# A change to a kernel

A Trainium2 kernel in raw Bass for eight cores. Each change is traced through the code before it is run; then its result is given, and at the end why.

## The inputs

From the reference program:

~~~python
kernel_name = 'mk_cond_seq_d1_seqx_r2_7b0f0c'
~~~

The reference program's inputs, by name, type and shape, before any split over the cores:

~~~text
x: float32 [2, 2048, 512]
cond_1024: float32 [2, 512]
L0_cond_ln1_w: float32 [512]
L0_cond_ln1_b: float32 [512]
L0_cond_ln2_w: float32 [512]
L0_cond_ln2_b: float32 [512]
L0_cond_ada_w: float32 [512, 3072]
L0_cond_ada_b: float32 [3072]
L0_cond_qkv_w: float32 [512, 1536]
L0_cond_qkv_b: float32 [1536]
L0_cond_proj_w: float32 [512, 512]
L0_cond_proj_b: float32 [512]
L0_cond_fc1_w: float32 [512, 2048]
L0_cond_fc1_b: float32 [2048]
L0_cond_fc2_w: float32 [2048, 512]
L0_cond_fc2_b: float32 [512]
~~~

## The kernel

This version passes the check below. Parts that the changes do not touch are left out, as marked.

~~~python
from contextlib import ExitStack
import numpy as np
import concourse.bass as bass
from concourse import mybir
F32 = mybir.dt.float32
F32R = mybir.dt.float32r
ALU = mybir.AluOpType
ACT = mybir.ActivationFunctionType
AX_X = mybir.AxisListType.X
NCORES = 8
P = 128
B, L, D = 2, 2048, 512
H, HD = 16, 32
FF = 4 * D
LN_EPS = 1e-5
KT = D // P
FT = FF // P
PER_ROW = NCORES // B
CH = L // PER_ROW
NCH = L // CH
TT = CH // P
HG = P // HD
NG = H // HG
NKT = L // P
SCALE = 1.0 / float(np.sqrt(np.float32(HD)))
NADA = 6
STACK = 3 * HD
PIECES = 3 * HG
C_COND, C_LN1W, C_LN1B, C_LN2W, C_LN2B = 0, 4, 8, 12, 16
C_ADAB = 20
C_QKVB = C_ADAB + NADA * KT
C_FC1B = C_QKVB + 3 * KT
N_COLS = C_FC1B + FT
OUT = []
for _c in range(NCH):
    OUT += [("k", _c, _g) for _g in range(NG)]
    if _c == 0:
        OUT += [("q", _c, _g) for _g in range(NG)]
    for _t in range(TT):
        OUT.append(("v", _c, _t))
        if _c in (1, 2):
            _piece = 2 * _c + _t // 2
            OUT.append((("part", "sum")[_t % 2], _c, _piece))
OUT.remove(("k", NCH - 1, 0))
OUT.insert(OUT.index(("v", NCH - 2, TT - 1)), ("k", NCH - 1, 0))
U = {item: u for u, item in enumerate(OUT)}
FIRST = [U[("k", c, 0)] for c in range(NCH)] + [len(OUT)]
KQ = [item for item in OUT if item[0] in "kq"]
NBANK = 3
NST = 4
FOUR_BANKS = 8
def slot(u):
    return u % (NBANK + 1) if u < FOUR_BANKS else u % NBANK
def turns_before(u):
    return [w for w in range(u) if slot(w) == slot(u)]
MXQ = HG * TT
MX = MXQ * NCH
AHEAD = 8
TURN_AT = NKT - 2
MX_COUNTS = (HG,) * TURN_AT + (2, AHEAD - 2)
RING = 4
LAG = 2
PAIRS, QUADS = NKT // 2, NKT // 4
LAST = NG - 1
EARLY = 4
def split_terms(a_hi, a_lo, b_hi, b_lo):
    return ((a_hi, b_hi), (a_hi, b_lo), (a_lo, b_hi))
def max_use(s, k):
    return (MX + 1) * s + k
def turn_use(s):
    return (MX + 1) * s + MX
MX_INSIDE = ((0,) * 11 + (2,), (2,) * 6 + (1, 1, 2, 1, 1, 2), (2,) * 13, (0, 0, 4, 4, 4, 4, 8))
def maxima_in_phase1(u):
    counts = [n for chunk in MX_INSIDE for n in chunk]
    at = sum(counts[:u])
    return [(m // MX, m % MX) for m in range(at, at + counts[u])]
HEADS = range(HG)
LAST_PAIRS = (0, 2, 4, 5)
LAST_PAIR_AT = {0: 4, 2: 8, 4: 12, 5: 16}
FIRST_DIRECT = 2
def paired(s, p):
    return s < LAST or p in LAST_PAIRS
def maxima_in_step(s, kt):
    if kt < TURN_AT:
        return [(s + 1, k) for k in range(AHEAD + sum(MX_COUNTS[:kt]), AHEAD + sum(MX_COUNTS[:kt + 1]))] if s + 1 < NG else []
    return [(s + 2, k) for k in range(sum(MX_COUNTS[TURN_AT:kt]), sum(MX_COUNTS[TURN_AT:kt + 1]))] if s + 2 < NG else []
def tile_at(c, pos):
    return pos - 2 if c == 0 else pos
def sum_units(s):
    return [(p, p % 2 == 1) for p in range(PAIRS)]
SUMS_AT = {p: 2 * p + 4 for p in range(PAIRS)}
DEN_AT, RECIP_AT, NORM_AT = 3, 6, 10
def pair_slot(s, p):
    return p % 4 if s < LAST else LAST_PAIRS.index(p)
def all_summed(s):
    return QUADS * (s + 1) if s < LAST else QUADS * LAST + 1
def overlay(nc, ctx, name, *layouts):
    made, size = {}, 0
    for layout in layouts:
        with ExitStack() as trial:
            for n, shape, dt in layout:
                made[n] = trial.enter_context(nc.sbuf_tensor(n, shape, dt))
        size = max(size, sum(int(np.prod(shape[1:])) for _, shape, _ in layout))
    ctx.enter_context(nc.sbuf_tensor(f"{name}_space", [P, size], F32))
    return made
def build(nc, ins, out):
    with ExitStack() as ctx:
        def sb(name, shape, dt=F32):
            return ctx.enter_context(nc.sbuf_tensor(name, shape, dt))
        def sem(name):
            return ctx.enter_context(nc.semaphore(name))
        k_dram = nc.dram_tensor("k_dram", [NG, NCH, P, 2, CH], F32)
        q_dram = nc.dram_tensor("q_dram", [NG, P, 2, CH], F32)
        rec_dram = nc.dram_tensor("rec_dram", [HG, CH], F32)
        ident = sb("ident", [P, P])
        pick4 = sb("pick4", [P, P])
        ones = sb("ones", [P, HD])
        minus_half = sb("minus_half", [P, 1])
        scrap = sb("scrap", [P, 2])
        cols = sb("cols", [P, N_COLS])
        expc, den, rden, silu = sb("expc", [P, KT]), sb("den", [P, KT]), sb("rden", [P, KT]), sb("silu", [P, KT])
        silu_rep = sb("silu_rep", [P, KT, HD])
        mod = sb("mod", [P, 4, KT])
        mod_t = sb("mod_t", [P, 2, KT])
        mod_w, mod_b = sb("mod_w", [P, 2, KT]), sb("mod_b", [P, 2, KT])
        mod_b_rep, qkv_b = sb("mod_b_rep", [P, KT, HD]), sb("qkv_b", [P, 3 * KT])
# ... lines 127 to 132 left out
        W = [P, KT, D]
# ... lines 134 to 160 left out
        ks, vs, qs = [r["ks0"], r["ks1"]], r["vs"], [r[f"qs{n}"] for n in range(3)]
# ... lines 162 to 164 left out
        ada = [r["ada0"], r["ada1"], r["ada2"], r["ada3"], r["ada2"], r["ada3"]]
        hT_hi, hT_lo = [r["hT_hi0"], r["hT_hi1"]], [r["hT_lo0"], r["hT_lo1"]]
        x_in, xn = [r["x_in0"], r["x_in1"]], [r["xn0"], r["xn1"]]
        st, part = [r[f"st{n}"] for n in range(NST)], r["part"]
        prob, pair = [r[f"prob{n}"] for n in range(RING)], [r[f"pair{n}"] for n in range(4)]
# ... lines 170 to 176 left out
        bank = [ctx.enter_context(nc.psum_tensor(f"bank{n}", [P, CH], F32)) for n in range(8)]
        mx_ps, ring_ps = bank[0:3], bank[3:6]
# ... lines 179 to 181 left out
        o_ps, den_ps = bank[6], bank[7]
# ... lines 183 to 186 left out
        ada_loaded = [sem(f"ada_loaded{n}") for n in range(NADA)]
# ... lines 188 to 194 left out
        ones_copied = sem("ones_copied")
        m_loaded = [sem(f"m_loaded{n}") for n in range(NG)]
        tail_loaded, wp_loaded, b2_loaded = sem("tail_loaded"), sem("wp_loaded"), sem("b2_loaded")
        w1_loaded = [sem(f"w1_loaded{n}") for n in range(4)]
        w2_loaded = [sem(f"w2_loaded{n}") for n in range(4)]
        out_stored = sem("out_stored")
        zeroed, pick_zeroed, consts_set, ident_done, ones_set = sem("zeroed"), sem("pick_zeroed"), sem("consts_set"), sem("ident_done"), sem("ones_set")
        expc_done, den_done, rden_done, silu_done, rep_done, pick_done = (sem(f"{n}_done") for n in ("expc", "den", "rden", "silu", "rep", "pick"))
        part_full, part_done, col_full, col_done = sem("part_full"), sem("part_done"), sem("col_full"), sem("col_done")
        mod_tmp, mod_done = sem("mod_tmp"), sem("mod_done")
        wk_hi_done, wk_lo_done, w_hi_done, w_lo_done = (sem(n) for n in ("wk_hi_done", "wk_lo_done", "w_hi_done", "w_lo_done"))
        b_rep_done, qkv_b_done = sem("b_rep_done"), sem("qkv_b_done")
        stats_done, mv_done, eps_done, rstd_done = sem("stats_done"), sem("mv_done"), sem("eps_done"), sem("rstd_done")
        xn_done, turned, hT_hi_done, hT_done = sem("xn_done"), sem("turned"), sem("hT_hi_done"), sem("hT_done")
        out_full, hi_done = sem("out_full"), sem("hi_done")
        out_free = [sem(f"out_free{n}") for n in range(NBANK + 1)]
        mx_full, mx_free, m16_done = sem("mx_full"), sem("mx_free"), sem("m16_done")
        s_full, exp_done, values_done, sums_done = sem("s_full"), sem("exp_done"), sem("values_done"), sem("sums_done")
        pool_pairs = sem("pool_pairs")
# ... lines 214 to 221 left out
        fc2_done, acc_full, b2_gated, x1_biased, out_done = (sem(n) for n in ("fc2_done", "acc_full", "b2_gated", "x1_biased", "out_done"))
        def freed(u):
            return out_free[slot(u)], len(turns_before(u)) + 1
        def stored(n):
            kind, c, g = KQ[n]
            if (kind, c, g) == ("k", NCH - 1, 0):
                return k_loaded[0][c], 16 * PIECES
            return (k_stored[g], 16 * (c + 1)) if kind == "k" else (q_stored[g], 16)
        def score_bank(n):
            m = n - HG * NKT * LAST
            return ring_ps[n % NBANK] if m < 0 else (ring_ps + mx_ps)[m % (2 * NBANK)]
        def f_bank(f):
            return bank[f - 2] if 2 <= f < EARLY else f_ps[f % 2]
        def last_in_bank(f):
            return f - EARLY if f < EARLY + 2 else f - 2
        def turn_bank(n):
            return tr_first[n] if n < TT else tr_ps[n % 2]
        def pair_added(s, p, j):
            before = sum(paired(a, b) for a in range(NG) for b in range(PAIRS) if (a, b) < (s, p))
            return pool_pairs, HG * before + j + 1
        def add_pair(engine, s, p, j):
            n = PAIRS * s + pair_slot(s, p) if s == LAST else PAIRS * s + p
            if j == 0 and n >= 4:
                engine.wait_ge(sums_done, (n - 4) // 2 + 1)
            engine.wait_ge(exp_done, HG * (NKT * s + 2 * p + 1) + j + 1)
            engine.tensor_tensor(pair[pair_slot(s, p)][:, j, :], prob[2 * p % RING][:, j, :], prob[(2 * p + 1) % RING][:, j, :],
                                 ALU.add).then_inc(pool_pairs, 1)
        x_v = ins["x"].rearrange("(t p) d -> p t d", p=P)
        out_v = out.rearrange("(t p) d -> p t d", p=P)
        block = ctx.enter_context(nc.Block())
        @block.sync
        def _(sp):
            def load_x(h):
                if h >= 2:
                    sp.wait_ge(xn_done, 2 * h - 2)
                sp.dma_start(x_in[h % 2][:, :, :], x_v[:, 2 * h:2 * h + 2, :]).then_inc(x_loaded[h % 2], 16)
            def load_ada(n):
                sp.dma_start(ada[n][:, :, :], ins["ada_w"][n].rearrange("(k p) n -> p k n", p=P)).then_inc(ada_loaded[n], 16)
            def load_wk(n):
                half = slice(2 * n, 2 * n + 2)
                sp.dma_start(w_raw[0][:, half, :], ins["qkv_w"].rearrange("(k p) n -> p k n", p=P)[:, half, D:2 * D]).then_inc(wk_loaded[n], 16)
            def stage_out(n, u):
                kind, c, g = KQ[n]
                sp.wait_ge(*freed(u))
                dst = k_dram[g, c, :, :, :] if kind == "k" else q_dram[g, :, :, :]
                sp.dma_start(dst, st[n % NST][:, :, :].bitcast(F32)).then_inc(stored(n)[0], 16)
            def stack_k(n, u):
                _, c, g = KQ[n]
                sp.wait_ge(hi_done, n + 1)
                for at, half in enumerate((0, 0, 1)):
                    if half:
                        sp.wait_ge(*freed(u))
                    for j in range(HG):
                        sp.dma_start(ks[g][at * HD:(at + 1) * HD, j, c * CH:(c + 1) * CH].bitcast(F32),
                                     st[n % NST][j * HD:(j + 1) * HD, half, :].bitcast(F32)).then_inc(k_loaded[g][c], 16)
            def load_k(g, c):
                sp.wait_ge(k_stored[g], 16 * (c + 1))
                for at, half in enumerate((0, 0, 1)):
                    sp.dma_start(ks[g % 2][at * HD:(at + 1) * HD, :, c * CH:(c + 1) * CH].bitcast(F32),
                                 k_dram[g, c, :, half, :].rearrange("(j p) t -> p j t", p=HD)).then_inc(k_loaded[g][c], 16)
            def load_q(g):
                sp.wait_ge(q_stored[g], 16)
                for at, half in enumerate((0, 1, 0)):
                    sp.dma_start(qs[g % 3][at * HD:(at + 1) * HD, :, :].bitcast(F32),
                                 q_dram[g, :, half, :].rearrange("(j p) t -> p j t", p=HD)).then_inc(q_loaded[g], 16)
            def store_max(s):
                sp.wait_ge(mx_free, turn_use(s) + 1)
                sp.dma_start(qs[s % 3][STACK:STACK + 1, :, :].bitcast(F32).rearrange("o j (q p) -> o (j q) p", p=P),
                             mrow[:, :].bitcast(F32)).then_inc(m_loaded[s], 16)
            def invert(s):
                sp.wait_ge(den_copied, s + 1)
                sp.dma_start(den_flat[:, :], rec[0:P:HD, :].rearrange("j (r q) -> j r q", r=HD)).then_inc(den_spread, 16)
                sp.wait_ge(rec_done, s + 1)
                sp.dma_start(rec_dram[:, :].rearrange("j (r q) -> (j r) q", r=HD), rec_flat[:, :]).then_inc(rec_stored, 16)
                sp.wait_ge(rec_stored, 16 * (s + 1))
                sp.dma_start(rec[:, :], rec_dram[:, None, :].to_broadcast([HG, HD, CH])).then_inc(rec_loaded, 16)
            sp.dma_start(cols[:, :], ins["cols"]).then_inc(cols_loaded, 16)
            load_x(0)
# ... lines 300 to 302 left out
            load_wk(1)
            load_ada(0)
            for n in (1, 2):
                at = (n - 1) * 2 * D
                sp.dma_start(w_raw[n][:, :, :], ins["qkv_w"].rearrange("(k p) n -> p k n", p=P)[:, :, at:at + D]).then_inc(w_loaded[n], 16)
            load_x(2)
            load_x(3)
            sp.wait_ge(consts_set, 2)
            for n in range(2):
                sp.dma_start(ks[0][STACK:STACK + 1, 2 * n:2 * n + 2, :].bitcast(F32).rearrange("o j (q p) -> o (j q) p", p=HD), ones[:, :]).then_inc(ones_set, 16)
            late = None
            for u, (kind, c, i) in enumerate(OUT):
                pos = u - FIRST[c]
                if (kind, c, i) == ("k", NCH - 1, 0):
                    stack_k(KQ.index((kind, c, i)), u)
                elif kind in "kq":
                    stage_out(KQ.index((kind, c, i)), u)
                if late:
                    late()
# ... lines 322 to 327 left out
                    load_q(pos - 1)
                if c + 2 < NCH and tile_at(c, pos) in (4, 8):
                    load_x(2 * (c + 2) + tile_at(c, pos) // 8)
                if c == 0 and pos == 9:
                    for n, piece in enumerate((2, 5)):
                        sp.dma_start(gates[:, n, :], ins["ada_b"][None, piece * D:(piece + 1) * D].to_broadcast([P, D])).then_inc(bc_loaded, 16)
                    sp.wait_ge(out_full, U[("q", 0, NG - 1)] + 1)
                    load_ada(2)
                    load_ada(3)
                if c == 1 and pos in (8, 11):
                    n = 4 + (pos == 11)
                    sp.wait_ge(out_full, U[("part", 1, n - 2)] + 1)
                    load_ada(n)
            sp.wait_ge(out_full, U[("k", NCH - 1, NG - 1)] + 1)
            load_k(1, 0)
            store_max(0)
            for c in range(1, NCH):
                load_k(1, c)
            sp.wait_ge(ones_set, 32)
            sp.dma_start(ks[1][STACK:STACK + 1, :, :].bitcast(F32), ks[0][STACK:STACK + 1, :, :].bitcast(F32)).then_inc(ones_copied, 16)
            for s in range(2):
                if s >= 1:
# ... lines 350 to 360 left out
            sp.dma_start(wp_raw[:, :, :], ins["proj_w"].rearrange("(k p) n -> p k n", p=P)).then_inc(wp_loaded, 16)
            sp.dma_start(bp_bc[:, :], ins["proj_b"][None, :].to_broadcast([P, D])).then_inc(tail_loaded, 16)
            sp.dma_start(xres[:, :, :], x_v[:, 0:TT, :]).then_inc(tail_loaded, 16)
            def load_w1(n):
                sp.dma_start(w1_raw[n][:, :, :], ins["fc1_w"].rearrange("(k p) n -> p k n", p=P)[:, :, n * D:(n + 1) * D]).then_inc(w1_loaded[n], 16)
            def load_w2(n):
                sp.dma_start(w2_raw[n][:, :, :], ins["fc2_w"].rearrange("(f p) n -> p f n", p=P)[:, 4 * n:4 * n + 4, :]).then_inc(w2_loaded[n], 16)
# ... lines 368 to 373 left out
            for n in range(1, 4):
                load_w1(n)
                load_w2(n)
                if n == 1:
                    sp.wait_ge(norm_done, LAST + TT)
                    sp.dma_start(b2_bc[:, :], ins["fc2_b"][None, :].to_broadcast([P, D])).then_inc(b2_loaded, 16)
            for k in range(TT):
                sp.wait_ge(out_done, k + 1)
# ... lines 382 to 384 left out
        def _(pool):
            nc.gpsimd.memset(ident[:, :], 0.0).then_inc(zeroed, 1)
            nc.gpsimd.memset(minus_half[:, :], -0.5).then_inc(consts_set, 1)
            pool.wait_ge(zeroed, 1)
            nc.gpsimd.affine_select(out=ident[:, :], in_=ident[:, :], compare_op=ALU.not_equal, fill=1.0, base=0,
                                    pattern=[[-1, P]], channel_multiplier=1).then_inc(ident_done, 1)
            nc.gpsimd.memset(ones[:, :], 1.0).then_inc(consts_set, 1)
            def rstds(n, slot):
                pool.wait_ge(eps_done, n + 1)
                nc.gpsimd.tensor_tensor(rstd[:, slot:slot + 1], var_eps[:, slot:slot + 1], minus_half[:, :], ALU.pow).then_inc(rstd_done, 1)
            pool.wait_ge(consts_set, 1)
            for n in range(NKT):
                rstds(n, n % TT)
            for s in range(NG):
                for p in range(PAIRS):
                    if paired(s, p):
                        for j in range(HG):
                            add_pair(pool, s, p, j)
            for k in range(TT):
                rstds(NKT + k, k)
        @block.tensor
        def _(pe):
            def row_parts(dst, vec, mat, sem_):
                for k in range(KT):
                    last = nc.tensor.matmul(dst[k * HD:(k + 1) * HD, :], vec[:, k, :], mat[:, k, :], start=True, stop=True)
                last.then_inc(sem_, 1)
            def partials(dst, n, sem_):
                pe.wait_ge(ada_loaded[n], 16)
                row_parts(dst, silu_rep, ada[n], sem_)
            def columns(dst, n, sem_):
                for m in range(KT):
                    last = nc.tensor.matmul(dst[:, m:m + 1], part[:, n % 2, m * P:(m + 1) * P], pick4[:, 0:1], start=True, stop=True)
                last.then_inc(sem_, 1)
            def transposes(n):
                pe.wait_ge(xn_done, n + 1)
                if n >= TT:
                    pe.wait_ge(hT_done, n - 1)
                for j in range(KT):
                    last = nc.tensor.transpose(turn_bank(n)[:, j, :], xn[n % 2][:, j * P:(j + 1) * P], ident[:, :])
                last.then_inc(turned, 1)
            def maximum(s, k):
# ... lines 426 to 428 left out
                if j == 0 and q == 0:
                    pe.wait_ge(k_loaded[s][c], 16 * PIECES if (s, c) == (0, NCH - 1) else 48)
                n = max_use(s, k)
                if n >= NBANK:
# ... lines 433 to 435 left out
                elif n == 2:
                    pe.wait_ge(*freed(FOUR_BANKS - 1))
                nc.tensor.matmul(mx_ps[n % NBANK][:, :], qs[s % 3][0:STACK, j, q * P:(q + 1) * P],
                                 ks[s % 2][0:STACK, j, c * CH:(c + 1) * CH], start=True, stop=True).then_inc(mx_full, 1)
            def turn_max(s):
                n = turn_use(s)
                pe.wait_ge(m16_done, s + 1)
                pe.wait_ge(mx_free, n - NBANK + 1)
                nc.tensor.transpose(mx_ps[n % NBANK][0:MXQ, 0:P], m16[:, :], ident[:, :]).then_inc(mx_full, 1)
            def output(u, halfway=None):
                kind, c, i = OUT[u]
                dst = out_ps[slot(u)]
                if turns_before(u):
                    pe.wait_ge(*freed(turns_before(u)[-1]))
                if kind == "part":
                    if i > 2:
                        pe.wait_ge(out_full, u)
                    partials(dst, i, out_full)
                elif kind == "sum":
                    pe.wait_ge(*freed(U[("part", c, i)]))
                    if i in (2, 5):
                        nc.tensor.matmul(dst[:, :], pick4[:, :], part[:, i % 2, :], start=True, stop=True).then_inc(out_full, 1)
                    else:
                        columns(dst, i, out_full)
                else:
                    if u == FIRST[c]:
                        pe.wait_ge(hT_done, TT * (c + 1))
                    if c == 0 and (kind, i) in (("q", 0), ("v", 0)):
                        pe.wait_ge(w_lo_done, "kqv".index(kind))
                    w = "kqv".index(kind)
                    inner = maxima_in_phase1(u)
                    first = 2 * KT if (1, 0) in inner else 0
                    given = n = 0
                    for k in range(KT):
# ... lines 470 to 476 left out
                        for lhs, rhs in terms:
                            last = nc.tensor.matmul(dst[:, :], lhs, rhs, start=(n == 0), stop=(n == 3 * KT - 1))
                            n += 1
                            if n == 3 * KT:
                                last.then_inc(out_full, 1)
                            if n == first:
                                turn_max(0)
# ... lines 484 to 491 left out
            def early_ada(at, n):
                if at >= 1:
                    pe.wait_ge(part_done, at)
                partials(mx_ps[0], n, part_full)
            def early_bias(at, n):
                pe.wait_ge(part_done, at)
                pe.wait_ge(b_rep_done, 1)
                if n >= 1:
                    pe.wait_ge(w_loaded[n], 16)
                row_parts(mx_ps[0], mod_b_rep, w_raw[n], part_full)
            def early_columns(at):
                pe.wait_ge(part_done, at + 1)
                if at in (1, 2):
                    pe.wait_ge(col_done, at)
                elif at >= 3:
                    pe.wait_ge(qkv_b_done, at - 2)
                columns(mx_ps[1], at, col_full)
            def keep_busy(count):
                for _ in range(count):
                    nc.tensor.matmul(ring_ps[0][:, 0:P], ident[:, :], ident[:, :], start=True, stop=True)
            pe.wait_ge(ident_done, 1)
            keep_busy(27)
            transposes(0)
            keep_busy(2)
            transposes(1)
            pe.wait_ge(rep_done, KT)
# ... lines 518 to 525 left out
            def first_terms(u, k):
                f = slice(u * P, (u + 1) * P)
                for n, (lhs, rhs) in enumerate(split_terms(w_hi[0][:, k, f], w_lo[0][:, k, f], hT_hi[0][:, k, :], hT_lo[0][:, k, :])):
                    last = nc.tensor.matmul(ring_ps[u][:, :], lhs, rhs, start=(k == 0 and n == 0), stop=(k == KT - 1 and n == 2))
                if k == KT - 1:
                    last.then_inc(out_full, 1)
            pe.wait_ge(hT_done, TT)
            for k in range(KT):
# ... lines 534 to 550 left out
            def score(s, kt, j):
# ... lines 552 to 557 left out
                elif n < NBANK:
                    for u in range(len(OUT) - NBANK, len(OUT)):
                        if u % NBANK == n:
                            pe.wait_ge(*freed(u))
                else:
                    pe.wait_ge(exp_done, n - NBANK + 1)
                nc.tensor.matmul(score_bank(n)[:, :], ks[s % 2][:, j, kt * P:(kt + 1) * P], qs[s % 3][:, j, :],
                                 start=True, stop=True).then_inc(s_full, 1)
            def values(s, kt):
                if kt == 0 and s >= 1:
                    pe.wait_ge(o_copied, s)
                pe.wait_ge(exp_done, HG * (NKT * s + kt + 1))
                for j in range(HG):
                    f = slice(s * P + j * HD, s * P + (j + 1) * HD)
                    last = nc.tensor.matmul(o_ps[j * HD:(j + 1) * HD, :], vs[:, kt, f], prob[kt % RING][:, j, :],
                                            start=(kt == 0), stop=(kt == NKT - 1))
                last.then_inc(values_done, 1)
            def key_sums(s, p, ends):
                if p == 0 and s >= 1:
                    pe.wait_ge(den_copied, s)
                pe.wait_ge(*pair_added(s, p, HG - 1))
                for j in range(HG):
                    last = nc.tensor.matmul(den_ps[j * HD:(j + 1) * HD, :], ones[:, :], pair[pair_slot(s, p)][:, j, :],
                                            start=(s < LAST and p == 0), stop=(s < LAST and (p, ends) == sum_units(s)[-1]))
                if ends:
                    last.then_inc(sums_done, 1)
            def direct_sums(kt):
                if kt == FIRST_DIRECT:
                    pe.wait_ge(den_copied, LAST)
                for j in range(HG):
                    last = nc.tensor.matmul(den_ps[j * HD:(j + 1) * HD, :], ones[:, :], prob[kt % RING][:, j, :],
                                            start=(kt == FIRST_DIRECT), stop=(kt == NKT - 1))
                if kt == NKT - 1:
                    last.then_inc(sums_done, 1)
            def values_last(kt):
                pe.wait_ge(exp_done, HG * (NKT * LAST + kt + 1))
                if not paired(LAST, kt // 2):
                    direct_sums(kt)
                values(LAST, kt)
            def narrow(s, kt):
# ... lines 598 to 612 left out
            def proj(k, g):
                tok = slice(k * P, (k + 1) * P)
                for n, (lhs, rhs) in enumerate(split_terms(a_hi[:, g, tok], a_lo[:, g, tok], wp_hi[:, g, :], wp_lo[:, g, :])):
                    last = nc.tensor.matmul(proj_ps[k][:, :], lhs, rhs, start=(g == 0 and n == 0), stop=(g == LAST and n == 2))
                return last
            for s in range(NG):
# ... lines 619 to 621 left out
                if s == 0:
                    pe.wait_ge(ones_set, 32)
                    pe.wait_ge(consts_set, 2)
                for kt in range(NKT):
# ... lines 626 to 643 left out
            def turn_den():
                pe.wait_ge(den_copied, NG)
                for q in range(TT):
                    last = nc.tensor.transpose(den_turn[:, q, :], rec[:, q * P:(q + 1) * P], ident[:, :])
                last.then_inc(den_turned, 1)
            def turn_rec():
                pe.wait_ge(rec_spread, 1)
                for q in range(TT):
                    last = nc.tensor.transpose(rec_ps[:, q * P:(q + 1) * P], rec[:, q * P:(q + 1) * P], ident[:, :])
                last.then_inc(rec_turned, 1)
            def proj_last(k):
                pe.wait_ge(a_lo_done, LAST + k + 1)
                proj(k, LAST).then_inc(proj_full, 1)
            def turn_m(k):
                pe.wait_ge(xm_done, k + 1)
                if k == 0:
                    pe.wait_ge(o_copied, NG)
                if k >= 2:
                    pe.wait_ge(h32m_done, k - 1)
                for j in range(KT):
                    last = nc.tensor.transpose(tr_ps[k % 2][:, j, :], xm[k % 2][:, j * P:(j + 1) * P], ident[:, :])
                last.then_inc(xm_turned, 1)
# ... lines 666 to 697 left out
            def early_fc1(f):
                if f == 0:
                    pe.wait_ge(w1_lo_done, 1)
                    pe.wait_ge(norm_done, LAST + TT)
                    pe.wait_ge(h2_done, 2)
                if f >= 2:
                    pe.wait_ge(x1_done, f - 1)
                fc1(f, 0)
# ... lines 706 to 741 left out
        def _(act):
            def upper_h(n):
                c, tok = n // TT, slice(n % TT * P, (n % TT + 1) * P)
                act.wait_ge(turned, n + 1)
                if n % TT == 0 and c >= 1:
                    act.wait_ge(out_full, max(FIRST[c - 1], 1))
                nc.scalar.activation(hT_hi[c % 2][:, :, tok], turn_bank(n)[:, :, :], ACT.Copy).then_inc(hT_hi_done, 1)
            def copy_part(at):
                act.wait_ge(part_full, at + 1)
                if at >= 2:
                    act.wait_ge(col_full, at - 1)
                nc.scalar.activation(part[:, at % 2, :], mx_ps[0][:, :], ACT.Copy).then_inc(part_done, 1)
            act.wait_ge(cols_loaded, 16)
            nc.scalar.activation(expc[:, :], cols[:, C_COND:C_COND + KT], ACT.Exp, scale=-1.0).then_inc(expc_done, 1)
            def upper(n):
                act.wait_ge(w_loaded[n], 16)
                act.wait_ge(mod_done, 1)
                for k in range(KT):
                    nc.scalar.activation(w_hi[n][:, k, :], w_raw[n][:, k, :], ACT.Identity, scale=mod_w[:, 0, k:k + 1]).then_inc(w_hi_done, 1)
            def upper_k():
                act.wait_ge(mod_done, 1)
                for k in range(KT):
                    act.wait_ge(wk_loaded[k // 2], 16)
                    nc.scalar.activation(w_hi[0][:, k, :], w_raw[0][:, k, :], ACT.Identity, scale=mod_w[:, 0, k:k + 1]).then_inc(wk_hi_done, 1)
# ... lines 766 to 774 left out
            for u, (kind, c, i) in enumerate(OUT):
                src = out_ps[slot(u)]
                if kind in "kq":
                    n = KQ.index((kind, c, i))
                    act.wait_ge(out_full, u + 1)
                    if n >= NST:
                        act.wait_ge(*stored(n - NST))
                    act.wait_ge(qkv_b_done, 1 if kind == "k" else 2)
                    at = (KT if kind == "k" else 0) + i
                    nc.scalar.activation(st[n % NST][:, 0, :], src[:, :], ACT.Identity, bias=qkv_b[:, at:at + 1]).then_inc(hi_done, 1)
                elif kind == "v":
                    act.wait_ge(out_full, u + 1)
                    nc.scalar.activation(vs[:, TT * c + i, :], src[:, :], ACT.Copy).then_inc(out_free[slot(u)], 1)
                elif kind == "part":
                    act.wait_ge(out_full, u + 1)
                    nc.scalar.activation(part[:, i % 2, :], src[:, :], ACT.Copy).then_inc(out_free[slot(u)], 1)
                pos = u - FIRST[c]
                at = tile_at(c, pos)
                if c + 1 < NCH and at in (1, 3, 5, 7):
                    upper_h(TT * (c + 1) + at // 2)
                if u == 2:
                    copy_part(3)
                if u == 3:
                    copy_part(4)
                    upper(2)
            def exponential(s, kt, j):
                n = NKT * s + kt
                act.wait_ge(s_full, HG * n + j + 1)
                if n >= RING:
                    act.wait_ge(values_done, n - RING + 1)
                    if paired((n - RING) // NKT, (n - RING) % NKT // 2):
                        act.wait_ge(*pair_added((n - RING) // NKT, (n - RING) % NKT // 2, j))
                nc.scalar.activation(prob[kt % RING][:, j, :], score_bank(HG * n + j)[:, :], ACT.Exp, scale=SCALE).then_inc(exp_done, 1)
            def copy_outputs(s):
                act.wait_ge(values_done, NKT * (s + 1))
                nc.scalar.activation(aT[:, s, :], o_ps[:, :], ACT.Copy).then_inc(o_copied, 1)
            def upper1(n):
                act.wait_ge(w1_loaded[n], 16)
                if n == 1:
                    act.wait_ge(sums_done, all_summed(LAST))
                nc.scalar.activation(w1_hi[n][:, :, :], w1_raw[n][:, :, :], ACT.Copy).then_inc(w1_hi_done, 1)
            def copy_denominators(s):
                act.wait_ge(sums_done, all_summed(s))
                if s >= 1:
                    act.wait_ge(norm_done, s)
                nc.scalar.activation(rec[:, :], den_ps[:, :], ACT.Copy).then_inc(den_copied, 1)
            for s in range(NG):
                for kt in range(NKT):
# ... lines 823 to 829 left out
            def upper_a(k):
                act.wait_ge(norm_done, LAST + k + 1)
                act.wait_ge(qkv_b_done, 3)
                tok, at = slice(k * P, (k + 1) * P), 2 * KT + LAST
                nc.scalar.activation(a_hi[:, LAST, tok], aT[:, LAST, tok], ACT.Identity, bias=qkv_b[:, at:at + 1]).then_inc(a_hi_tiles, 1)
            def upper2(n):
                act.wait_ge(w2_gated, n + 1)
                if n == 0:
                    act.wait_ge(values_done, NKT * NG)
                nc.scalar.activation(w2_hi[n][:, :, :], w2_raw[n][:, :, :], ACT.Copy).then_inc(w2_hi_done, 1)
            def upper_m(k):
                act.wait_ge(xm_turned, k + 1)
                if k >= 2:
                    act.wait_ge(h2_done, k - 1)
                for j in range(KT):
                    last = nc.scalar.activation(h32m[k % 2][:, j, :], tr_ps[k % 2][:, j, :], ACT.Identity,
                                                bias=mod_b[:, 1, j:j + 1], scale=mod_w[:, 1, j:j + 1])
                last.then_inc(h32m_done, 1)
                act.wait_ge(h32m_done, k + 1)
                nc.scalar.activation(h2_hi[:, :, k * P:(k + 1) * P], h32m[k % 2][:, :, :], ACT.Copy).then_inc(h2_hi_done, 1)
            for k in range(TT):
                upper_a(k)
# ... lines 852 to 868 left out
        def _(dve):
            def tile_stats(n, x, slot):
                nc.vector.bn_stats(stats[:, slot, :], x).then_inc(stats_done, 1)
                dve.wait_ge(stats_done, n + 1)
                nc.vector.tensor_copy(scrap[:, 0:2], cols[:, 0:2])
                nc.vector.bn_aggr(mv[:, slot, :], stats[:, slot, :]).then_inc(mv_done, 1)
                dve.wait_ge(mv_done, n + 1)
                nc.vector.tensor_scalar(var_eps[:, slot:slot + 1], mv[:, slot, 1:2], LN_EPS, None, ALU.add).then_inc(eps_done, 1)
            def x_stats(n):
                dve.wait_ge(x_loaded[n // 2 % 2], 16 * (n // 4 + 1))
                tile_stats(n, x_in[n // 2 % 2][:, n % 2, :], n % TT)
            def normalise(n):
                dve.wait_ge(rstd_done, n + 1)
                if n >= 2:
                    dve.wait_ge(turned, n - 1)
                slot = n % TT
                nc.vector.tensor_scalar(xn[n % 2][:, :], x_in[n // 2 % 2][:, n % 2, :], mv[:, slot, 0:1], rstd[:, slot:slot + 1],
                                        ALU.subtract, ALU.mult).then_inc(xn_done, 1)
            def lower_h(n):
                c, tok = n // TT, slice(n % TT * P, (n % TT + 1) * P)
                dve.wait_ge(hT_hi_done, n + 1)
                nc.vector.tensor_tensor(hT_lo[c % 2][:, :, tok], turn_bank(n)[:, :, :], hT_hi[c % 2][:, :, tok].bitcast(F32),
                                        ALU.subtract).then_inc(hT_done, 1)
            def lower(n):
                if n == 2:
                    dve.wait_ge(part_full, 5)
                for k in range(KT):
                    dve.wait_ge(w_hi_done, KT * (n - 1) + k + 1)
                    last = nc.vector.scalar_tensor_tensor(w_lo[n][:, k, :], w_raw[n][:, k, :], mod_w[:, 0, k:k + 1], w_hi[n][:, k, :].bitcast(F32),
                                                          ALU.mult, ALU.subtract)
                last.then_inc(w_lo_done, 1)
            def lower_k(k):
                dve.wait_ge(wk_hi_done, k + 1)
                nc.vector.scalar_tensor_tensor(w_lo[0][:, k, :], w_raw[0][:, k, :], mod_w[:, 0, k:k + 1], w_hi[0][:, k, :].bitcast(F32),
                                               ALU.mult, ALU.subtract).then_inc(wk_lo_done, 1)
            def modulation_scale(n):
                lw = (C_LN1W, C_LN2W)[n]
                nc.vector.scalar_tensor_tensor(mod_w[:, n, :], mod[:, 2 * n + 1, :], 1.0, cols[:, lw:lw + KT], ALU.add, ALU.mult).then_inc(mod_done, 1)
            def modulation_shift(n):
                lb = (C_LN1B, C_LN2B)[n]
                nc.vector.scalar_tensor_tensor(mod_t[:, n, :], mod[:, 2 * n + 1, :], 1.0, cols[:, lb:lb + KT], ALU.add, ALU.mult).then_inc(mod_tmp, 1)
                dve.wait_ge(mod_tmp, n + 1)
                nc.vector.tensor_tensor(mod_b[:, n, :], mod_t[:, n, :], mod[:, 2 * n, :], ALU.add).then_inc(mod_done, 1)
            def maximum(s, k):
                n = max_use(s, k)
                c, jq = k // MXQ, k % MXQ
                dve.wait_ge(mx_full, n + 1)
                nc.vector.tensor_reduce(mpart[:, jq, c:c + 1], mx_ps[n % NBANK][:, :], AX_X, ALU.max).then_inc(mx_free, 1)
            def combine(s):
                dve.wait_ge(mx_free, max_use(s, MX - 1) + 1)
                nc.vector.tensor_reduce(m16[:, :], mpart[:, :, :], AX_X, ALU.max).then_inc(m16_done, 1)
            def negate(s):
                n = turn_use(s)
                dve.wait_ge(mx_full, n + 1)
                if s >= 1:
                    dve.wait_ge(m_loaded[s - 1], 16)
                nc.vector.tensor_scalar(mrow[:, :], mx_ps[n % NBANK][0:MXQ, 0:P], -1.0, None, ALU.mult).then_inc(mx_free, 1)
# ... lines 926 to 939 left out
            def modulation_column(at, n):
                dve.wait_ge(col_full, at + 1)
                nc.vector.tensor_tensor(mod[:, n, :], mx_ps[1][:, 0:KT], cols[:, C_ADAB + n * KT:C_ADAB + (n + 1) * KT], ALU.add).then_inc(col_done, 1)
                dve.wait_ge(col_done, at + 1)
            def bias_column(at, n):
                dve.wait_ge(col_full, at + 1)
                nc.vector.tensor_tensor(qkv_b[:, n * KT:(n + 1) * KT], mx_ps[1][:, 0:KT], cols[:, C_QKVB + n * KT:C_QKVB + (n + 1) * KT], ALU.add).then_inc(qkv_b_done, 1)
# ... lines 947 to 1007 left out
            def reciprocals(s):
                dve.wait_ge(den_spread, 16 * (s + 1))
                nc.vector.reciprocal(rec_flat[:, :], den_flat[:, :]).then_inc(rec_done, 1)
            def late_work():
                def gate_wp():
                    dve.wait_ge(wp_loaded, 16)
                    nc.vector.tensor_tensor(wp_raw[:, :, :], wp_raw[:, :, :], gates[:, 0:1, :].to_broadcast([P, KT, D]), ALU.mult).then_inc(wp_gated, 1)
                def gate_bias():
                    dve.wait_ge(tail_loaded, 32)
                    nc.vector.tensor_tensor(bp_bc[:, :], bp_bc[:, :], gates[:, 0, :], ALU.mult).then_inc(res_biased, 1)
                def add_bias():
                    dve.wait_ge(res_biased, 1)
                    nc.vector.tensor_tensor(xres[:, :, :], xres[:, :, :], bp_bc[:, :].rearrange("p (o d) -> p o d", o=1).to_broadcast([P, TT, D]), ALU.add).then_inc(res_biased, 1)
                def wp_upper():
                    dve.wait_ge(wp_gated, 1)
                    nc.vector.tensor_copy(wp_hi[:, :, :], wp_raw[:, :, :]).then_inc(wp_hi_done, 1)
                def wp_lower():
                    dve.wait_ge(wp_hi_done, 1)
                    nc.vector.tensor_tensor(wp_lo[:, :, :], wp_raw[:, :, :], wp_hi[:, :, :].bitcast(F32), ALU.subtract).then_inc(wp_lo_done, 1)
                def w1_upper():
                    dve.wait_ge(w1_loaded[0], 16)
                    nc.vector.tensor_copy(w1_hi[0][:, :, :], w1_raw[0][:, :, :]).then_inc(w1_hi_done, 1)
                def w1_lower():
                    dve.wait_ge(w1_hi_done, 1)
                    nc.vector.tensor_tensor(w1_lo[0][:, :, :], w1_raw[0][:, :, :], w1_hi[0][:, :, :].bitcast(F32), ALU.subtract).then_inc(w1_lo_done, 1)
                def split_a(g):
                    at = 2 * KT + g
                    dve.wait_ge(norm_done, g + 1)
                    dve.wait_ge(res_biased, 2)
                    dve.wait_ge(qkv_b_done, 3)
                    nc.vector.tensor_scalar(a_hi[:, g, :], aT[:, g, :], qkv_b[:, at:at + 1], None, ALU.add).then_inc(a_hi_done, 1)
                    dve.wait_ge(a_hi_done, g + 1)
                    nc.vector.scalar_tensor_tensor(a_lo[:, g, :], aT[:, g, :], qkv_b[:, at:at + 1], a_hi[:, g, :].bitcast(F32),
                                                   ALU.add, ALU.subtract).then_inc(a_lo_done, 1)
# ... lines 1042 to 1061 left out
            def normalise_a(k):
                tok = slice(k * P, (k + 1) * P)
                nc.vector.tensor_tensor(aT[:, LAST, tok], aT[:, LAST, tok], rec_ps[:, tok], ALU.mult).then_inc(norm_done, 1)
            def lower_a(k):
                tok, at = slice(k * P, (k + 1) * P), 2 * KT + LAST
                dve.wait_ge(a_hi_tiles, k + 1)
                nc.vector.scalar_tensor_tensor(a_lo[:, LAST, tok], aT[:, LAST, tok], qkv_b[:, at:at + 1], a_hi[:, LAST, tok].bitcast(F32),
                                               ALU.add, ALU.subtract).then_inc(a_lo_done, 1)
            def residual(k):
                dve.wait_ge(proj_full, k + 1)
                dve.wait_ge(res_biased, 2)
                nc.vector.tensor_tensor(xres[:, k, :], proj_ps[k][:, :], xres[:, k, :], ALU.add).then_inc(x1_done, 1)
                dve.wait_ge(x1_done, k + 1)
                tile_stats(NKT + k, xres[:, k, :], k)
            def normalise_m(k):
                dve.wait_ge(rstd_done, NKT + k + 1)
                if k >= 2:
                    dve.wait_ge(xm_turned, k - 1)
                nc.vector.tensor_scalar(xm[k % 2][:, :], xres[:, k, :], mv[:, k, 0:1], rstd[:, k:k + 1], ALU.subtract, ALU.mult).then_inc(xm_done, 1)
            def split_m(k):
                tok = slice(k * P, (k + 1) * P)
                dve.wait_ge(h2_hi_done, k + 1)
                nc.vector.tensor_tensor(h2_lo[:, :, tok], h32m[k % 2][:, :, :], h2_hi[:, :, tok].bitcast(F32), ALU.subtract).then_inc(h2_done, 1)
# ... lines 1085 to 1095 left out
            def lower2(n):
                dve.wait_ge(w2_hi_done, n + 1)
                nc.vector.tensor_tensor(w2_lo[n][:, :, :], w2_raw[n][:, :, :], w2_hi[n][:, :, :].bitcast(F32), ALU.subtract).then_inc(w2_lo_done, 1)
            def lower1(n):
                dve.wait_ge(w1_hi_done, n + 1)
                nc.vector.tensor_tensor(w1_lo[n][:, :, :], w1_raw[n][:, :, :], w1_hi[n][:, :, :].bitcast(F32), ALU.subtract).then_inc(w1_lo_done, 1)
            def quarter1(k):
                dve.wait_ge(w1_hi_done, 2)
                done = nc.vector.tensor_tensor(w1_lo[1][:, k, :], w1_raw[1][:, k, :], w1_hi[1][:, k, :].bitcast(F32), ALU.subtract)
                if k == KT - 1:
                    done.then_inc(w1_lo_done, 1)
            def gate_w2(n):
                dve.wait_ge(w2_loaded[n], 16)
                nc.vector.tensor_tensor(w2_raw[n][:, :, :], w2_raw[n][:, :, :], gates[:, 1:2, :].to_broadcast([P, 4, D]), ALU.mult).then_inc(w2_gated, 1)
            def gate_b2():
                dve.wait_ge(b2_loaded, 16)
                nc.vector.tensor_tensor(b2_bc[:, :], b2_bc[:, :], gates[:, 1, :], ALU.mult).then_inc(b2_gated, 1)
            def add_b2(k):
                dve.wait_ge(b2_gated, 1)
                dve.wait_ge(xm_done, k + 1)
                nc.vector.tensor_tensor(xres[:, k, :], xres[:, k, :], b2_bc[:, :], ALU.add).then_inc(x1_biased, 1)
# ... lines 1117 to 1157 left out
_COLUMNS = ("ln1_w", "ln1_b", "ln2_w", "ln2_b", "ada_b", "qkv_b", "fc1_b")
_WHOLE = ("qkv_w", "ada_b", "proj_w", "proj_b", "fc1_w", "fc2_w", "fc2_b")
def build_program(nc, shapes):
    ins = {name: nc.dram_tensor(f"in_{name}", shape, F32, kind="ExternalInput").ap() for name, shape in shapes.items()}
    out = nc.dram_tensor("out_0", (CH, D), F32, kind="ExternalOutput").ap()
    build(nc, ins, out)
# ... lines 1164 to 1172 left out
        b, at = core // PER_ROW, core % PER_ROW * CH
# ... lines 1174 to 1182 left out
    rows = [np.concatenate([r.results[PER_ROW * b + n]["out_0"] for n in range(PER_ROW)]) for b in range(B)]
    return np.stack(rows)
~~~

## The check

Each version is built for the chip and then run in the instruction-level simulator with its race detector on. The run must end, and the outputs must be finite and agree with the reference within bounds. A version can fail by a data race, a semaphore race, a deadlock, NaN or inf, wrong values, a read of memory that it has not written, or a refusal by the build. The simulator fills memory that was never written with NaN and refuses most reads of bytes that still belong to an earlier tile.

## Change 1, to the kernel above

~~~diff
--- before.py
+++ after.py
@@ -38,9 +38,8 @@
         OUT += [("q", _c, _g) for _g in range(NG)]
     for _t in range(TT):
         OUT.append(("v", _c, _t))
-        if _c in (1, 2):
-            _piece = 2 * _c + _t // 2
-            OUT.append((("part", "sum")[_t % 2], _c, _piece))
+        if _c in (1, 2) and _t % 2:
+            OUT.append(("sum", _c, 2 * _c + _t // 2))
 OUT.remove(("k", NCH - 1, 0))
 OUT.insert(OUT.index(("v", NCH - 2, TT - 1)), ("k", NCH - 1, 0))
 U = {item: u for u, item in enumerate(OUT)}
@@ -69,7 +68,7 @@
     return (MX + 1) * s + k
 def turn_use(s):
     return (MX + 1) * s + MX
-MX_INSIDE = ((0,) * 11 + (2,), (2,) * 6 + (1, 1, 2, 1, 1, 2), (2,) * 13, (0, 0, 4, 4, 4, 4, 8))
+MX_INSIDE = ((0,) * 11 + (2,), (2,) * 10, (2,) * 7 + (3,) * 4, (0, 0, 4, 4, 4, 4, 8))
 def maxima_in_phase1(u):
     counts = [n for chunk in MX_INSIDE for n in chunk]
     at = sum(counts[:u])
@@ -114,7 +113,7 @@
         rec_dram = nc.dram_tensor("rec_dram", [HG, CH], F32)
         ident = sb("ident", [P, P])
         pick4 = sb("pick4", [P, P])
-        ones = sb("ones", [P, HD])
+        ones = sb("ones", [P, P])
         minus_half = sb("minus_half", [P, 1])
         scrap = sb("scrap", [P, 2])
         cols = sb("cols", [P, N_COLS])
@@ -201,7 +200,7 @@
         zeroed, pick_zeroed, consts_set, ident_done, ones_set = sem("zeroed"), sem("pick_zeroed"), sem("consts_set"), sem("ident_done"), sem("ones_set")
         expc_done, den_done, rden_done, silu_done, rep_done, pick_done = (sem(f"{n}_done") for n in ("expc", "den", "rden", "silu", "rep", "pick"))
         part_full, part_done, col_full, col_done = sem("part_full"), sem("part_done"), sem("col_full"), sem("col_done")
-        mod_tmp, mod_done = sem("mod_tmp"), sem("mod_done")
+        mod_tmp, mod_done, rows_done = sem("mod_tmp"), sem("mod_done"), sem("rows_done")
         wk_hi_done, wk_lo_done, w_hi_done, w_lo_done = (sem(n) for n in ("wk_hi_done", "wk_lo_done", "w_hi_done", "w_lo_done"))
         b_rep_done, qkv_b_done = sem("b_rep_done"), sem("qkv_b_done")
         stats_done, mv_done, eps_done, rstd_done = sem("stats_done"), sem("mv_done"), sem("eps_done"), sem("rstd_done")
@@ -309,7 +308,7 @@
             load_x(3)
             sp.wait_ge(consts_set, 2)
             for n in range(2):
-                sp.dma_start(ks[0][STACK:STACK + 1, 2 * n:2 * n + 2, :].bitcast(F32).rearrange("o j (q p) -> o (j q) p", p=HD), ones[:, :]).then_inc(ones_set, 16)
+                sp.dma_start(ks[0][STACK:STACK + 1, 2 * n:2 * n + 2, :].bitcast(F32).rearrange("o j (q p) -> o (j q) p", p=HD), ones[:, 0:HD]).then_inc(ones_set, 16)
             late = None
             for u, (kind, c, i) in enumerate(OUT):
                 pos = u - FIRST[c]
@@ -334,9 +333,9 @@
                     sp.wait_ge(out_full, U[("q", 0, NG - 1)] + 1)
                     load_ada(2)
                     load_ada(3)
-                if c == 1 and pos in (8, 11):
-                    n = 4 + (pos == 11)
-                    sp.wait_ge(out_full, U[("part", 1, n - 2)] + 1)
+                if c == 1 and pos in (5, 9):
+                    n = 4 + (pos == 9)
+                    sp.wait_ge(rows_done, KT * (n - 3))
                     load_ada(n)
             sp.wait_ge(out_full, U[("k", NCH - 1, NG - 1)] + 1)
             load_k(1, 0)
@@ -392,9 +391,25 @@
             def rstds(n, slot):
                 pool.wait_ge(eps_done, n + 1)
                 nc.gpsimd.tensor_tensor(rstd[:, slot:slot + 1], var_eps[:, slot:slot + 1], minus_half[:, :], ALU.pow).then_inc(rstd_done, 1)
+            def ada_rows(n, k):
+                row = part[:, n % 2, :]
+                if k == 0:
+                    pool.wait_ge(ada_loaded[n], 16)
+                    pool.wait_ge(silu_done, 1)
+                    if n < 4:
+                        pool.wait_ge(col_full, 5)
+                    else:
+                        pool.wait_ge(out_full, U[("sum", 1, n - 2)] + 1)
+                    nc.gpsimd.tensor_scalar(row, ada[n][:, k, :], silu[:, k:k + 1], None, ALU.mult).then_inc(rows_done, 1)
+                else:
+                    pool.wait_ge(rows_done, KT * (n - 2) + k)
+                    nc.gpsimd.scalar_tensor_tensor(row, ada[n][:, k, :], silu[:, k:k + 1], row, ALU.mult, ALU.add).then_inc(rows_done, 1)
             pool.wait_ge(consts_set, 1)
             for n in range(NKT):
                 rstds(n, n % TT)
+                if n >= 2 * TT:
+                    for k in range(2):
+                        ada_rows(2 + (n - 2 * TT) // 2, n % 2 * 2 + k)
             for s in range(NG):
                 for p in range(PAIRS):
                     if paired(s, p):
@@ -411,9 +426,9 @@
             def partials(dst, n, sem_):
                 pe.wait_ge(ada_loaded[n], 16)
                 row_parts(dst, silu_rep, ada[n], sem_)
-            def columns(dst, n, sem_):
+            def columns(dst, n, rows, sem_):
                 for m in range(KT):
-                    last = nc.tensor.matmul(dst[:, m:m + 1], part[:, n % 2, m * P:(m + 1) * P], pick4[:, 0:1], start=True, stop=True)
+                    last = nc.tensor.matmul(dst[:, m:m + 1], part[:, n % 2, m * P:(m + 1) * P], rows[:, 0:1], start=True, stop=True)
                 last.then_inc(sem_, 1)
             def transposes(n):
                 pe.wait_ge(xn_done, n + 1)
@@ -447,16 +462,12 @@
                 dst = out_ps[slot(u)]
                 if turns_before(u):
                     pe.wait_ge(*freed(turns_before(u)[-1]))
-                if kind == "part":
-                    if i > 2:
-                        pe.wait_ge(out_full, u)
-                    partials(dst, i, out_full)
-                elif kind == "sum":
-                    pe.wait_ge(*freed(U[("part", c, i)]))
+                if kind == "sum":
+                    pe.wait_ge(rows_done, KT * (i - 1))
                     if i in (2, 5):
-                        nc.tensor.matmul(dst[:, :], pick4[:, :], part[:, i % 2, :], start=True, stop=True).then_inc(out_full, 1)
+                        nc.tensor.matmul(dst[:, :], ones[:, :], part[:, i % 2, :], start=True, stop=True).then_inc(out_full, 1)
                     else:
-                        columns(dst, i, out_full)
+                        columns(dst, i, ones, out_full)
                 else:
                     if u == FIRST[c]:
                         pe.wait_ge(hT_done, TT * (c + 1))
@@ -505,7 +516,7 @@
                     pe.wait_ge(col_done, at)
                 elif at >= 3:
                     pe.wait_ge(qkv_b_done, at - 2)
-                columns(mx_ps[1], at, col_full)
+                columns(mx_ps[1], at, pick4, col_full)
             def keep_busy(count):
                 for _ in range(count):
                     nc.tensor.matmul(ring_ps[0][:, 0:P], ident[:, :], ident[:, :], start=True, stop=True)
@@ -577,7 +588,7 @@
                     pe.wait_ge(den_copied, s)
                 pe.wait_ge(*pair_added(s, p, HG - 1))
                 for j in range(HG):
-                    last = nc.tensor.matmul(den_ps[j * HD:(j + 1) * HD, :], ones[:, :], pair[pair_slot(s, p)][:, j, :],
+                    last = nc.tensor.matmul(den_ps[j * HD:(j + 1) * HD, :], ones[:, 0:HD], pair[pair_slot(s, p)][:, j, :],
                                             start=(s < LAST and p == 0), stop=(s < LAST and (p, ends) == sum_units(s)[-1]))
                 if ends:
                     last.then_inc(sums_done, 1)
@@ -585,7 +596,7 @@
                 if kt == FIRST_DIRECT:
                     pe.wait_ge(den_copied, LAST)
                 for j in range(HG):
-                    last = nc.tensor.matmul(den_ps[j * HD:(j + 1) * HD, :], ones[:, :], prob[kt % RING][:, j, :],
+                    last = nc.tensor.matmul(den_ps[j * HD:(j + 1) * HD, :], ones[:, 0:HD], prob[kt % RING][:, j, :],
                                             start=(kt == FIRST_DIRECT), stop=(kt == NKT - 1))
                 if kt == NKT - 1:
                     last.then_inc(sums_done, 1)
@@ -785,9 +796,6 @@
                 elif kind == "v":
                     act.wait_ge(out_full, u + 1)
                     nc.scalar.activation(vs[:, TT * c + i, :], src[:, :], ACT.Copy).then_inc(out_free[slot(u)], 1)
-                elif kind == "part":
-                    act.wait_ge(out_full, u + 1)
-                    nc.scalar.activation(part[:, i % 2, :], src[:, :], ACT.Copy).then_inc(out_free[slot(u)], 1)
                 pos = u - FIRST[c]
                 at = tile_at(c, pos)
                 if c + 1 < NCH and at in (1, 3, 5, 7):
~~~

### Trace

1. Inventory, in diff order.
 - `OUT`: the `part` units go, and `sum` stays after odd v tiles. This moves `U`, `FIRST` and `slot(u)`.
 - `MX_INSIDE`: maxima per unit.
 - `ones` grows from [128,32] to [128,128], 384 bytes per partition. No total can be formed.
 - New semaphore `rows_done`. The sync DMA of `ones` uses `0:HD`.
 - Sync: `load_ada(4)` and `load_ada(5)` move to c=1, pos 5 and 9, behind `rows_done`.
 - Pool: `ada_rows` writes `part[:, n % 2, :]` from `ada[n]` and `silu`.
 - PE: `columns` gets an operand, the `part` branch goes, `sum` reads `ones`, and the key sums slice `ones[:, 0:HD]`.
 - ACT: the copy of `part` units goes.

2. Unit list. c=0 is u 0..11. c=1 is k 12..15, v0 16, v1 17, sum2 18, v2 19, v3 20, sum3 21. c=2 is k 22..25, v0 26, v1 27, sum4 28, v2 29, then k(3,0) 30, v(2,3) 31, sum5 32. Then k 33..35 and v 36..39. `FIRST` = [0,12,22,30,40]. The `MX_INSIDE` lengths are 12+10+11+7 = 40, equal to `len(OUT)`. The counts are 2+20+26+24 = 72, which is MX 64 plus AHEAD 8, the same total as the old 2+20+26+24.

3. Do maxima outrun their keys? Chunk 1 maxima start at k=16: 2 in u=11 and 14 in u 12..18, so at u=19, after k(1,0) at 12. k=32 comes at u=27, after k(2,0) at 22. Before u=29 the count is 36; four units of 3 make 48 at the end of u=32. k=48 falls at u=35, after k(3,0) at 30. Each is guarded by `k_loaded[s][c]`, so order does not depend on the spacing. The pacing lines in `output` and parts of `maximum` are left out.

4. Are positions that printed code needs still present? `load_x` uses pos 4 and 8 in c=1: u=16 and 20. `upper_h` uses 1,3,5,7: u=13,15,17,19 in c=1 and 23,25,27,29 in c=2. The missing position of c=2 is now 8, because u=30 belongs to c=3; no printed line for c=2 names it. Left-out DVE and PE dispatch lines cannot be checked for that.

5. Arithmetic of the rows. `ada[n]` has row k*128+p at partition p, plane k. `ada_rows` gives sum over k of `ada[n][p,k,:]*silu[p,k]`. The column product with `ones[:, 0:1]` sums 128 partitions, giving the whole 512-term dot product. For pieces 2 and 5 the full `ones` matrix puts that sum in every output partition. `pick4` is right only for four groups of 32 replicated rows; the early columns still come from `row_parts` and still receive `pick4`. The two forms are matched correctly.

6. Counts of `rows_done`. Row k of piece n is increment 4*(n-2)+k+1. Piece 2 ends at 4, piece 3 at 8, piece 4 at 12, piece 5 at 16. PE waits `KT * (i - 1)`: 4, 8, 12, 16. Sync waits `KT * (n - 3)`: 4 before ada[4] overwrites ada2, 8 before ada[5] overwrites ada3. Each is the last Pool read of the old buffer. Only Pool increments, in a chain.

7. Pool neighbours. k=0 writes `row`; k=1 reads it in place. The Trainium skill's GPSIMD page says consecutive Pool instructions are no barrier between the cores. Here `pool.wait_ge(rows_done, KT * (n - 2) + k)` waits for the preceding row, so even a strict reading is satisfied. Input and output elements coincide and every operand is SBUF, as Pool requires. `silu` is fp32 [128,4], read through a [128,1] slice after `silu_done`.

8. Could Pool overwrite `part` while PE reads it? Early users are pieces 0..4, with `copy_part(4)` and column read 4 last; `col_full >= 5` covers both halves, and that read itself follows ACT's copy through `part_done`. Piece 4 reuses half 0 after out_full 19, the completion of sum2. Piece 5 reuses half 1 after out_full 22, sum3. Both exact.

9. Who orders `ones` before PE reads it at u=18? The old first PE read sat behind `pe.wait_ge(consts_set, 2)` in attention, and the new branch has no such wait. Is it a race? The ones memset increments `consts_set`, the second of two; sync passes `sp.wait_ge(consts_set, 2)` before it issues `load_ada(2)`; that DMA increments `ada_loaded[2]`; Pool waits 16 on it at `ada_rows(2,0)`; `rows_done` 4 follows; PE waits 4 before sum2. The chain is complete through semaphores, and later sums follow it on PE.

10. Cycle between Pool, sync and PE? For n=9 Pool finishes piece 2, needing `load_x(4)` (c=0, tile position 4, u=6) and `load_ada(2)` (u=9, after out_full 8). Sync stops at u=17 for 4. Piece 3 needs eps_done 12, hence `load_x(5)`, issued at u=10; sync stops at u=21 for 8. Neither needs a later sync item.
   Piece 4 starts after `rstds(12)`, which needs `load_x(6)` from u=16; it also needs ada[4] from u=17 and out_full 19. `load_x(7)` at u=20 waits xn_done 12, so rstd 11, which lies before piece 4. Piece 5 starts after `rstds(14)` and needs ada[5] from u=21 and out_full 22.

11. Does PE wait for a row behind a statistic it blocks itself? sum2 needs rstd 9, sum3 rstd 11, sum4 rstd 13, sum5 rstd 15. ACT's printed order needs tile 9 turned after u=15, tile 11 after u=19, tile 13 after u=25 and tile 15 after u=29. The sums are at 18, 21, 28 and 32. Tile 15 must in any case reach `hT_done` 16 before u=30. Every printed dependence points backward; the exact DVE placement is left out.

12. Removed waits. The old part unit took its own bank, which ACT freed. With the unit gone, `turns_before` recomputes the turn counts, so u=18 (slot 0) follows u=15 and u=21 follows u=18. `sum` keeps its bank wait at the head of `output`, and its `part` guard is replaced by `rows_done`. The final banks for `score` are u 37..39, slots 1, 2, 0: one each. Their frees come from ACT's v copies.

13. Late reuse of overlaid space. Pool's last `ada` read and `part` write precede rows_done 16, hence sum5 at u=32. Sync's `load_k(1, 0)` waits out_full `U[("k",3,3)]+1` = 36, which covers them. The overlay layouts are left out, so the other aliases stay unsettled but show no fault.

14. Weighing. Counts, buffer reuse and arithmetic agree. The riskiest new access is PE's early read of `ones` at u=18, closed by `pe.wait_ge(rows_done, KT * (i - 1))` together with sync's consts wait ahead of `load_ada(2)`. The residual risk is left-out position dispatch and the 384 added bytes. The forecast is that the version passes.

Verdict before the run: it passes the check (chance of passing: 84 in 100).

### Result

The version was refused by the build.

~~~text
ValueError: I-309: Engine Pool is invalid for TensorScalarPtr instruction. Must be DVE. A scalar_tensor_tensor runs only on the Vector engine (DVE), and the compiler refuses the program. Use nc.vector.scalar_tensor_tensor
  line 1171, in build_program: build(nc, ins, out)
  line 383, in build: @block.gpsimd
  line 412, in _: ada_rows(2 + (n - 2 * TT) // 2, n % 2 * 2 + k)
  line 406, in ada_rows: nc.gpsimd.scalar_tensor_tensor(row, ada[n][:, k, :], silu[:, k:k + 1], row, ALU.mult, ALU.add).then_inc(rows_done, 1)
~~~

## Trying a fix

The message names one instruction form: `nc.gpsimd.scalar_tensor_tensor`, line 406, which change 1 adds in `ada_rows` and which only the Vector engine accepts. The Pool loop calls the function first at n=8, for piece 2. Row k=0 takes `tensor_scalar` and passes this point; row k=1 takes the fused multiply and add, and the build stops. Step 7 weighed overlap and memory there, but not the engine. The repair can supply the same sum from Pool instructions: a multiply and then an add, with a wait between them. The product can replace its own plane of `ada[n]`, since each plane is used once, so no new buffer is needed. Keeping both on Pool preserves the change's aim. Every other printed `scalar_tensor_tensor` is on `nc.vector`.

~~~diff
--- before.py
+++ after.py
@@ -202,4 +202,5 @@
         part_full, part_done, col_full, col_done = sem("part_full"), sem("part_done"), sem("col_full"), sem("col_done")
         mod_tmp, mod_done, rows_done = sem("mod_tmp"), sem("mod_done"), sem("rows_done")
+        rows_scaled = sem("rows_scaled")
         wk_hi_done, wk_lo_done, w_hi_done, w_lo_done = (sem(n) for n in ("wk_hi_done", "wk_lo_done", "w_hi_done", "w_lo_done"))
         b_rep_done, qkv_b_done = sem("b_rep_done"), sem("qkv_b_done")
@@ -403,6 +404,8 @@
                     nc.gpsimd.tensor_scalar(row, ada[n][:, k, :], silu[:, k:k + 1], None, ALU.mult).then_inc(rows_done, 1)
                 else:
+                    nc.gpsimd.tensor_scalar(ada[n][:, k, :], ada[n][:, k, :], silu[:, k:k + 1], None, ALU.mult).then_inc(rows_scaled, 1)
+                    pool.wait_ge(rows_scaled, (KT - 1) * (n - 2) + k)
                     pool.wait_ge(rows_done, KT * (n - 2) + k)
-                    nc.gpsimd.scalar_tensor_tensor(row, ada[n][:, k, :], silu[:, k:k + 1], row, ALU.mult, ALU.add).then_inc(rows_done, 1)
+                    nc.gpsimd.tensor_tensor(row, ada[n][:, k, :], row, ALU.add).then_inc(rows_done, 1)
             pool.wait_ge(consts_set, 1)
             for n in range(NKT):
~~~

Pool now runs only `tensor_scalar`, a form that row k=0 already got past, and `tensor_tensor`. `rows_scaled` gains three per piece, so its waits run 1 to 12 exactly. `rows_done` keeps four per piece; its last add follows every product, so the reloads of `ada2` and `ada3` stay ordered. The new risks are one more semaphore and a later compiler refusal of the pointer scalar. The left-out position dispatch, which the refusal may have hidden, weighs more. Chance of passing: 77 in 100.

The patched version deadlocked.

~~~text
DeadlockException: Deadlock detected!
simulate(): machine quiescent with 62 timeline(s) still parked — deadlock:
  core 0 I-1292: parked on DeviceAcquire { device: Engine { engine: PE, component: WAIT_STAGE }, role: OTHER, parts: DeviceParts { mask: 65535, mode: 0 } }
  core 0 I-1292: parked on SemWait { wait: SyncWait { sync_type: semaphore, id: 191, ant_name: Some("hT_done"), wait_mode: sem_ge_imm, wait_value: Some(16), wait_reg: None }, receive_overhead_ns: 29 }
  core 0 I-1293: parked on DeviceAcquire { device: Engine { engine: PE, component: WAIT_STAGE }, role: OTHER, parts: DeviceParts { mask: 65535, mode: 0 } }
  core 0 I-1294: parked on DeviceAcquire { device: Engine { engine: PE, component: WAIT_STAGE }, role: OTHER, parts: DeviceParts { mask: 65535, mode: 0 } }
[cut]
~~~

### A second try, on top of the first

The first fault is gone: the build passes, and a deadlock it hid now shows. PE is parked on `hT_done` 16, which is `TT * (c + 1)` at c=3, so at k(3,0). `hT_done` counts the Vector engine's `lower_h`. Before change 1, chunk 2 had positions 0 to 9 ahead of k(3,0). Without the `part` units it is u 22..29, positions 0 to 7; k(3,0) at u=30 takes position 8, and v(2,3) is position 9. ACT still reaches `upper_h(15)` at position 7. The left-out Vector dispatch likely calls the matching `lower_h` at a position above 7, now missing or behind k(3,0). Step 4 saw the gap and left this dispatch unchecked. The repair must put those positions ahead of k(3,0); its natural place gives 0 to 9.

~~~diff
--- before.py
+++ after.py
@@ -41,6 +41,4 @@
         if _c in (1, 2) and _t % 2:
             OUT.append(("sum", _c, 2 * _c + _t // 2))
-OUT.remove(("k", NCH - 1, 0))
-OUT.insert(OUT.index(("v", NCH - 2, TT - 1)), ("k", NCH - 1, 0))
 U = {item: u for u, item in enumerate(OUT)}
 FIRST = [U[("k", c, 0)] for c in range(NCH)] + [len(OUT)]
~~~

Chunk 2 becomes u 22..31, and k(3,0) moves to u=32, behind positions 8 and 9. There are still 40 units. Maximum 48 falls at u=35, after k(3,0), and the last three banks stay with v units. sum5 at u=31 waits for Pool rows behind statistic 15, which tile 15 needs anyway. The main risk is a left-out line tied to positions 8 or 9 of chunk 3, which disappear, or a different cause in the left-out dispatch. Chance of passing: 73 in 100.

The patched version passed the check.

The run confirms that the pair of Pool instructions builds and that the deadlock is gone; the patched version was not run on a chip. Which position the left-out Vector dispatch needs stays a guess, as try 2 says. The patch cures both but gives up the early place of k(3,0). "must put those positions ahead" is too strong: the dispatch could be mended instead. "Pool now runs only" is false: `memset` and `affine_select` stay.

## Why change 1 failed

The rule behind the refusal comes from the build's message: a `scalar_tensor_tensor` runs only on the Vector engine. Before the change these lines were safe because PE's `row_parts` formed the products, and Pool had no fused instruction.

The second fault follows another rule: work that an engine issues at a unit's position is lost when the list loses that position. If a unit of PE waits for the count of that work, or for the count of work that comes behind something that itself waits for that unit, the unit never starts. PE's wait for `hT_done` stands in front of the first unit of chunk 3. Before the change the two `part` units of chunk 2 kept positions 8 and 9 ahead of it. The deadlock and the passing reorder fit this, but the dispatch itself is in left-out lines, so this second cause is inferred.

On a chip. The build refuses this version, so no program exists and nothing reaches a chip.

The trace in hindsight. Step 7 went wrong first. It examined exactly the refused instruction and closed with "every operand is SBUF, as Pool requires". It tested the memory of the operands and the order between cores, and assumed that Pool accepts the instruction itself.

The printed code held a warning, though no proof. Every `scalar_tensor_tensor` printed in the passing kernel is `nc.vector`: in `lower`, `lower_k`, `modulation_scale`, `modulation_shift`, `split_a` and `lower_a`. The instructions printed on Pool there are `memset`, `affine_select` and `tensor_tensor`. The change thus brought two new kinds to Pool, and step 14 should have left a doubt open on them; it named `ones` as the riskiest access instead.

Step 4 came close to the second fault. It found position 8 missing from chunk 2 and said that the left-out dispatch could not be checked, but it did not note that position 9 now comes behind k(3,0). Step 11 rightly named `hT_done` 16 before u=30 as a need and the Vector placement as left out. It did not ask whether `lower_h` on the Vector engine, which raises that count, could still meet the need with those positions gone or moved. Step 14 kept the dispatch as a residual risk, and the patched version passed once positions 8 and 9 came ahead of k(3,0). The unit list and `rows_done` values of steps 2 and 6 hold.

To carry over. When a change moves arithmetic to another engine, check each instruction kind against what that engine accepts, apart from its operands' memory. A fused `scalar_tensor_tensor` on Pool is refused by the build, while a `tensor_scalar` followed by a `tensor_tensor` passed there. When a change also shortens a list whose positions pace several engines, check that each position still comes before the unit that waits for its work.
